# A change to a kernel

A Trainium2 kernel in Tile. Each change is traced through the code before it is run; then its result is given, and at the end why.

## The inputs

From the reference program:

~~~python
kernel_name = 'mk_conv_attn_hybrid_d2_conv_nchw128_043e4c'
def setup_inputs(seed: int = 0):
    np.random.seed(seed)
    _w = jnp.asarray
    def _rec_inputs():
        import jax
        import jax.numpy as jnp
        _gk = jax.random.key(seed)
        x = -0.0005207 + 1.001 * jax.random.normal(jax.random.fold_in(_gk, 1), (4, 128, 64, 64), jnp.float32)
        return x
    x = _rec_inputs()
    def _L0_conv_setup():
        import jax, jax.numpy as jnp
        import numpy as np
        B, C, H, W = (4, 128, 64, 64)
        CQ = C // 2
        key = jax.random.key(seed)
        ks = jax.random.split(key, 7)
        std = float(np.sqrt(2.0 / C))
        return {'x': jax.random.normal(ks[0], (B, C, H, W), dtype=jnp.float32), 'Wq': jax.random.normal(ks[1], (CQ, C), dtype=jnp.float32) * std, 'bq': jnp.zeros((CQ,), dtype=jnp.float32), 'Wk': jax.random.normal(ks[2], (CQ, C), dtype=jnp.float32) * std, 'bk': jnp.zeros((CQ,), dtype=jnp.float32), 'Wv': jax.random.normal(ks[3], (C, C), dtype=jnp.float32) * std, 'bv': jnp.zeros((C,), dtype=jnp.float32)}
    _L0_conv_all = _L0_conv_setup()
    _L0_conv_in = {k: v for k, v in _L0_conv_all.items() if k in ('Wq', 'bq', 'Wk', 'bk', 'Wv', 'bv', )}
    del _L0_conv_all
    def _L1_attn_setup():
        import jax, jax.numpy as jnp
        import numpy as np
        B, T, C = (4, 4096, 128)
        key = jax.random.key(seed)
        k1, k2, k3, k4 = jax.random.split(key, 4)
        x = jax.random.normal(k1, (B, T, C), dtype=jnp.float32)
        s = 1.0 / np.sqrt(C)
        Wq = jax.random.normal(k2, (C, C), dtype=jnp.float32) * s
        Wk = jax.random.normal(k3, (C, C), dtype=jnp.float32) * s
        Wv = jax.random.normal(k4, (C, C), dtype=jnp.float32) * s
        return {'x': x, 'Wq': Wq, 'Wk': Wk, 'Wv': Wv}
    _L1_attn_all = _L1_attn_setup()
    _L1_attn_in = {k: v for k, v in _L1_attn_all.items() if k in ('Wq', 'Wk', 'Wv', )}
    del _L1_attn_all
    def _L1_ffn_setup():
        import jax, jax.numpy as jnp
        import numpy as np
        BN_EPS = 1e-05
        key = jax.random.key(seed)
        k1, k2, k3 = jax.random.split(key, 3)
        B, T, I, H = (64, 2048, 128, 128)
        x = jax.random.normal(k1, (B, T, I), dtype=jnp.float32)
        W = jax.random.normal(k2, (H, I), dtype=jnp.float32) * (1.0 / np.sqrt(I))
        V = jnp.linalg.qr(jax.random.normal(k3, (H, H), dtype=jnp.float32))[0]
        gamma = jnp.ones((H,), dtype=jnp.float32)
        beta = jnp.zeros((H,), dtype=jnp.float32)
        return {'x': x, 'W': W, 'V': V, 'gamma': gamma, 'beta': beta}
    _L1_ffn_all = _L1_ffn_setup()
    _L1_ffn_in = {k: v for k, v in _L1_ffn_all.items() if k in ('W', 'V', 'gamma', 'beta', )}
    del _L1_ffn_all
    return {
        "x": x,
        "L0_conv_Wq": _L0_conv_in["Wq"],
        "L0_conv_bq": _L0_conv_in["bq"],
        "L0_conv_Wk": _L0_conv_in["Wk"],
        "L0_conv_bk": _L0_conv_in["bk"],
        "L0_conv_Wv": _L0_conv_in["Wv"],
        "L0_conv_bv": _L0_conv_in["bv"],
        "L1_attn_Wq": _L1_attn_in["Wq"],
        "L1_attn_Wk": _L1_attn_in["Wk"],
        "L1_attn_Wv": _L1_attn_in["Wv"],
        "L1_ffn_W": _L1_ffn_in["W"],
        "L1_ffn_V": _L1_ffn_in["V"],
        "L1_ffn_gamma": _L1_ffn_in["gamma"],
        "L1_ffn_beta": _L1_ffn_in["beta"],
    }
~~~

## The kernel

This version passes the check below. Parts that the changes do not touch are left out, as marked.

~~~python
from contextlib import ExitStack
import concourse.bass as bass
import concourse.tile as tile
from concourse import mybir
from concourse.bass import ds, ts
from concourse.masks import make_identity
from concourse._compat import with_exitstack
F32 = mybir.dt.float32
AF = mybir.ActivationFunctionType
ALU = mybir.AluOpType
AX = mybir.AxisListType
PSUM = bass.MemoryType.PSUM
P = 128
QT = 512
NEG = -1.0e30
NSBUF = 18
TS = 128
@with_exitstack
def general_kernel(
    ctx: ExitStack,
    tc: tile.TileContext,
    x: bass.AP,
# ... lines 23 to 26 left out
):
    nc = tc.nc
    B, C, N = x.shape
    CQ = w0q.shape[1]
    NQ = N // QT
    G = 4
    assert C == P and 2 * CQ == P and N % QT == 0
    const = ctx.enter_context(tc.tile_pool(name="const", bufs=1))
    xpool = ctx.enter_context(tc.tile_pool(name="xres", bufs=1))
    X = xpool.tile([P, B, N], F32, name="X")
# ... lines 37 to 40 left out
    def load(src, shape, name):
        t = const.tile(shape, F32, name=name)
        nc.scalar.dma_start(out=t, in_=src)
        return t
    W0q = const.tile([P, 2, CQ], F32, name="W0q")
    W0k = const.tile([P, 2, CQ], F32, name="W0k")
    B0q = const.tile([P, 1], F32, name="B0q")
    B0k = const.tile([P, 1], F32, name="B0k")
# ... lines 49 to 54 left out
    B0v = const.tile([P, C], F32, name="B0v")
# ... lines 56 to 59 left out
    FW = load(fw, [P, C], "FW")
    FV = load(fv, [P, C], "FV")
    Fgamma = load(fgamma, [P, 1], "Fgamma")
    Fbeta = load(fbeta, [P, 1], "Fbeta")
    ident = const.tile([P, P], F32, name="ident")
    make_identity(nc, ident)
    ones = const.tile([P, P], F32, name="ones")
    nc.gpsimd.memset(ones, 1.0)
    mean_col = const.tile([P, 1], F32, name="mean_col")
    nc.gpsimd.memset(mean_col, 1.0 / C)
    mhalf = const.tile([P, 4], F32, name="mhalf")
    nc.gpsimd.memset(mhalf, -0.5)
    center = const.tile([P, P], F32, name="center")
    nc.gpsimd.tensor_scalar(center, ident, -1.0 / C, None, ALU.add)
    group = const.tile([P, P // G, G], F32, name="group")
# ... lines 75 to 80 left out
    mask = const.tile([P, 2, 2 * P], F32, name="mask")
# ... lines 82 to 86 left out
    def spread(cols, tmp, psum, name):
        diag = tmp.tile([P, 4, P], F32, tag="tmp", name=f"diag_{name}")
        nc.vector.tensor_tensor(
            diag,
            ident.unsqueeze(1).to_broadcast([P, 4, P]),
            cols.unsqueeze(2).to_broadcast([P, 4, P]),
            ALU.mult,
        )
        ps = psum.tile([P, QT], F32, tag="m", name=f"spread_{name}")
        nc.tensor.matmul(ps, lhsT=ones, rhs=diag.rearrange("p j i -> p (j i)"), start=True, stop=True)
        return ps
    def rsqrt(dst, src, eps, n):
        nc.vector.tensor_scalar(dst, src, eps, None, ALU.add)
        nc.gpsimd.tensor_tensor(dst, dst, mhalf[:, :n], ALU.pow)
    def layernorm(src, eps, tmp, small, psum, name, result):
        pc = psum.tile([P, QT], F32, tag="m", name=f"pc_{name}")
        nc.tensor.matmul(pc, lhsT=center, rhs=src, start=True, stop=True)
        xc = tmp.tile([P, QT], F32, tag="tmp", name=f"xc_{name}")
        nc.scalar.copy(xc, pc)
        sq = tmp.tile([P, QT], F32, tag="tmp", name=f"sq_{name}")
        nc.gpsimd.tensor_tensor(sq, xc, xc, ALU.mult)
        yield
        pv = psum.tile([P, 4], F32, tag="m", name=f"pv_{name}")
        for j in range(4):
            nc.tensor.matmul(pv[:, j : j + 1], lhsT=sq[:, ts(j, P)], rhs=mean_col, start=True, stop=True)
        rstd = small.tile([P, 4], F32, tag="rstd", name=f"rstd_{name}")
# ... lines 113 to 115 left out
        xn = tmp.tile([P, QT], F32, tag="xn", name=f"xn_{name}", bufs=2)
# ... lines 117 to 119 left out
    with ExitStack() as actx:
        kv = actx.enter_context(tc.tile_pool(name="kv", bufs=1))
        qp = actx.enter_context(tc.tile_pool(name="qp", bufs=3))
        sp = actx.enter_context(tc.tile_pool(name="sp", bufs=NSBUF))
        acc1 = actx.enter_context(tc.tile_pool(name="acc1", bufs=1))
        tmp = actx.enter_context(tc.tile_pool(name="tmp", bufs=4))
        small = actx.enter_context(tc.tile_pool(name="small", bufs=2))
        ps_pair = actx.enter_context(tc.tile_pool(name="ps_pair", bufs=2, space=PSUM))
        ps_av = actx.enter_context(tc.tile_pool(name="ps_av", bufs=2, space=PSUM))
        ps_m = actx.enter_context(tc.tile_pool(name="ps_m", bufs=2, space=PSUM))
        def project_v(V, xn, c, w, bias, name):
            pv = ps_m.tile([P, 4, C], F32, tag="m", name=f"pv_{name}")
            for j in range(4):
                nc.tensor.matmul(pv[:, j, :], lhsT=xn[:, ts(j, P)], rhs=w, start=True, stop=True)
            dst = V[:, 4 * c : 4 * c + 4, :]
            if bias is None:
                nc.vector.tensor_copy(dst, pv)
            else:
                nc.vector.tensor_tensor(dst, pv, bias.unsqueeze(1).to_broadcast([P, 4, C]), ALU.add)
        def attend(b, K, V, prepare, causal, scale, name):
            units = []
            for c in range(NQ):
                n = 2 * (c + 1) if causal else N // (2 * P)
                units += [(c, u, n) for u in range(n)]
            q, st, scores = {}, {}, {}
            gen = {}
            def advance(c, whole=False):
                if c >= NQ:
                    return
                if c not in gen:
                    q[c] = []
                    gen[c] = prepare(c, q[c])
                for _ in gen[c]:
                    if not whole:
                        return
            def first_col(c, u):
                return 2 * P * (u - 2 * c) if causal and u >= 2 * c else None
            def score(i):
                c, u, n = units[i]
                if u == 0:
                    advance(c, whole=True)
                    st[c] = {"mx": acc1.tile([P, 2, QT], F32, tag="mx", name=f"mx_{name}_{c}")}
# ... lines 162 to 164 left out
                ps = ps_pair.tile([P, 2, QT], F32, tag="pair", name=f"ps_{name}_{i}")
                for h in range(2):
                    rows = slice(0, P) if causal else ds(h * CQ, CQ)
                    nc.tensor.matmul(
                        ps[:, h, c0:], lhsT=K[rows, ts(2 * u + h, P)], rhs=Q[rows, c0:],
# ... lines 170 to 174 left out
                s = sp.tile([P, 2, QT], F32, tag="s", name=f"s_{name}_{i}")
# ... lines 176 to 178 left out
                else:
                    nc.vector.tensor_tensor(mx[:, :, c0:], ps[:, :, c0:], mx[:, :, c0:], ALU.max)
                scores[i] = s
                if u == n - 1:
                    m = tmp.tile([P, QT], F32, tag="tmp", name=f"m_{name}_{c}")
                    nc.vector.tensor_tensor(m, mx[:, 0, :], mx[:, 1, :], ALU.max)
                    st[c]["m"] = m
                else:
                    advance(c + 1)
            def maximum(c):
                pt = ps_m.tile([P, 4, P], F32, tag="m", name=f"pt_{name}_{c}")
                for j in range(4):
                    nc.tensor.transpose(pt[:, j, :], st[c]["m"][:, ts(j, P)], ident)
                m4 = small.tile([P, 4], F32, tag="m4", name=f"m4_{name}_{c}")
                nc.vector.tensor_reduce(m4, pt, AX.X, ALU.max)
                pm = spread(m4, tmp, ps_m, f"m_{name}_{c}")
                mb = acc1.tile([P, QT], F32, tag="mb", name=f"mb_{name}_{c}", bufs=2)
                nc.scalar.copy(mb, pm)
                st[c]["mb"] = mb
            def product(i):
                c, u, n = units[i]
                if u == 0:
                    st[c]["av"] = ps_av.tile([P, QT], F32, tag="av", name=f"av_{name}_{c}")
                    st[c]["sum"] = acc1.tile([P, 2, QT], F32, tag="sum", name=f"sum_{name}_{c}")
# ... lines 203 to 214 left out
                for h in range(2):
                    nc.tensor.matmul(
                        av[:, c0:], lhsT=V[:, 2 * u + h, :], rhs=s[:, h, :],
                        start=u == 0 and h == 0, stop=u == n - 1 and h == 1,
                    )
            def finish(c):
                av, total = st[c]["av"], st[c]["sum"]
                pz = ps_m.tile([P, 4], F32, tag="m", name=f"pz_{name}_{c}")
# ... lines 223 to 228 left out
                z4 = small.tile([P, 4], F32, tag="z4", name=f"z4_{name}_{c}")
# ... lines 230 to 232 left out
                r = tmp.tile([P, QT], F32, tag="tmp", name=f"r_{name}_{c}")
# ... lines 234 to 241 left out
            def step_endings():
                for g in list(ending):
                    if next(g, "done") == "done":
                        ending.remove(g)
            while i2 < len(units):
                c2 = units[i2][0]
                ahead = i1 < len(units) and i1 - i2 < NSBUF and units[i1][0] <= c2 + 1
                if ahead:
                    score(i1)
                    c, u, n = units[i1]
                    i1 += 1
                    if u == 0 and c > 0 and "mb" not in st[c - 1]:
                        maximum(c - 1)
                if not ahead or i1 - i2 >= NSBUF or i1 == len(units):
                    if "mb" not in st[c2]:
                        maximum(c2)
                    product(i2)
                    c, u, n = units[i2]
                    i2 += 1
                    step_endings()
# ... lines 262 to 265 left out
        for b in range(B):
            stats = small.tile([P, NQ, 6], F32, tag="stats", name=f"stats_{b}", bufs=2)
            for c in range(NQ):
                nc.vector.bn_stats(stats[:, c, :], X[:, b, ts(c, QT)])
            mv = small.tile([P, 2], F32, tag="mv", name=f"mv_{b}")
            nc.vector.bn_aggr(mv, stats.rearrange("p c s -> p (c s)"))
            gmat = group.rearrange("p a g -> p (a g)")
            pg = ps_m.tile([P, 2], F32, tag="m", name=f"pg_{b}")
            nc.tensor.matmul(pg, lhsT=gmat, rhs=mv, start=True, stop=True)
            gmv = small.tile([P, 2], F32, tag="gmv", name=f"gmv_{b}")
            nc.vector.tensor_copy(gmv, pg)
            dev = small.tile([P, 1], F32, tag="dev", name=f"dev_{b}")
            nc.vector.tensor_tensor(dev, mv[:, 0:1], gmv[:, 0:1], ALU.subtract)
            nc.vector.tensor_tensor(dev, dev, dev, ALU.mult)
            pd = ps_m.tile([P, 1], F32, tag="m", name=f"pd_{b}")
            nc.tensor.matmul(pd, lhsT=gmat, rhs=dev, start=True, stop=True)
            nc.vector.tensor_tensor(gmv[:, 1:2], pd, gmv[:, 1:2], ALU.add)
            grs = small.tile([P, 1], F32, tag="grs", name=f"grs_{b}")
            rsqrt(grs, gmv[:, 1:2], 1e-5, 1)
            def groupnorm(c, name):
                xn = tmp.tile([P, QT], F32, tag="xn", name=f"gn_{name}", bufs=2)
                nc.vector.tensor_scalar(xn, X[:, b, ts(c, QT)], gmv[:, 0:1], grs, ALU.subtract, ALU.mult)
                return xn
            K = kv.tile([P, N], F32, tag="K", name=f"K0_{b}")
            V = kv.tile([P, N // P, C], F32, tag="V", name=f"V0_{b}")
            for c in range(NQ):
                xn = groupnorm(c, f"kv_{b}_{c}")
                pk = ps_pair.tile([P, 2, QT], F32, tag="pair", name=f"pk0_{b}_{c}")
# ... lines 294 to 298 left out
            def prepare0(c, into):
                xn = groupnorm(c, f"q_{b}_{c}")
                yield
                pq = ps_pair.tile([P, 2, QT], F32, tag="pair", name=f"pq0_{b}_{c}")
                nc.tensor.matmul(
                    pq[:, 0, :], lhsT=W0q.rearrange("p h o -> p (h o)"), rhs=xn, start=True, stop=True
                )
                Q = qp.tile([P, QT], F32, tag="q", name=f"q0_{b}_{c}")
                nc.scalar.activation(Q, pq[:, 0, :], AF.Identity, bias=B0q)
                into.append(Q)
                yield
            attend(b, K, V, prepare0, False, 1.0, f"0_{b}")
            K = kv.tile([P, N], F32, tag="K", name=f"K1_{b}")
            V = kv.tile([P, N // P, C], F32, tag="V", name=f"V1_{b}")
            def prepare1(c, into):
# ... lines 314 to 316 left out
                pqk = ps_pair.tile([P, 2, QT], F32, tag="pair", name=f"pqk1_{b}_{c}")
                nc.tensor.matmul(pqk[:, 0, :], lhsT=W1q, rhs=xn, start=True, stop=True)
                nc.tensor.matmul(pqk[:, 1, :], lhsT=W1k, rhs=xn, start=True, stop=True)
                Q = qp.tile([P, QT], F32, tag="q", name=f"q1_{b}_{c}")
# ... lines 321 to 327 left out
    with ExitStack() as fctx:
        wxp = fctx.enter_context(tc.tile_pool(name="wx", bufs=1))
        tmp = fctx.enter_context(tc.tile_pool(name="ftmp", bufs=6))
        small = fctx.enter_context(tc.tile_pool(name="fsmall", bufs=4))
        yp = fctx.enter_context(tc.tile_pool(name="y", bufs=3))
        ps_m = fctx.enter_context(tc.tile_pool(name="fps_m", bufs=4, space=PSUM))
        ps_w = fctx.enter_context(tc.tile_pool(name="fps_w", bufs=2, space=PSUM))
        ps_y = fctx.enter_context(tc.tile_pool(name="fps_y", bufs=2, space=PSUM))
        WX = wxp.tile([P, N, B], F32, name="WX")
        stats = wxp.tile([P, B * NQ, 6], F32, name="fstats")
        def wx_steps(b, c):
            got = []
            yield from layernorm(X[:, b, ts(c, QT)], 1e-5, tmp, small, ps_m, f"f_{b}_{c}", got)
            pw = ps_w.tile([P, QT], F32, tag="w", name=f"pw_{b}_{c}")
            nc.tensor.matmul(pw, lhsT=FW, rhs=got[0], start=True, stop=True)
            nc.scalar.copy(WX[:, ts(c, QT), b], pw)
            nc.vector.bn_stats(stats[:, b * NQ + c, :], pw)
            yield
        running = []
        for b in range(B):
            for c in range(NQ):
                running.append(wx_steps(b, c))
                running = [g for g in running if next(g, "done") != "done"]
        while running:
            running = [g for g in running if next(g, "done") != "done"]
        mv = small.tile([P, 2], F32, tag="mv", name="fmv")
        nc.vector.bn_aggr(mv, stats.rearrange("p c s -> p (c s)"))
        gain = small.tile([P, 1], F32, tag="gain", name="fgain")
        rsqrt(gain, mv[:, 1:2], 1e-5, 1)
        nc.vector.tensor_tensor(gain, gain, Fgamma, ALU.mult)
        y0 = wxp.tile([P, B], F32, name="y0")
        nc.vector.memset(y0, 0.0)
        NCH = N // TS
        def seed(i):
            w = tmp.tile([P, TS, B], F32, tag="tmp", name=f"wn_{i}")
            nc.vector.tensor_scalar(w, WX[:, ts(i, TS), :], mv[:, 0:1], gain, ALU.subtract, ALU.mult)
            ps = ps_y.tile([P, TS, B], F32, tag="y", name=f"py_{i}")
            nc.tensor.matmul(
                ps.rearrange("p t b -> p (t b)"), lhsT=ident, rhs=w.rearrange("p t b -> p (t b)"),
                start=True, stop=False, skip_group_check=True,
            )
            return ps
        ps = seed(0)
        last = y0
        for i in range(NCH):
            Y = yp.tile([P, TS, B], F32, tag="Y", name=f"Y_{i}")
            following = None
            for s in range(TS):
                nc.tensor.matmul(
                    ps[:, s, :], lhsT=FV, rhs=last, start=False, stop=s == TS - 1, skip_group_check=True
                )
                nc.scalar.activation(Y[:, s, :], ps[:, s, :], AF.Sigmoid, bias=Fbeta)
                last = Y[:, s, :]
                if s == TS // 2 and i + 1 < NCH:
                    following = seed(i + 1)
            dst = X[:, :, ts(i, TS)]
            nc.vector.tensor_tensor(dst, dst, Y.rearrange("p t b -> p b t"), ALU.add)
            nc.sync.dma_start(out=out[:, :, ts(i, TS)].rearrange("b p t -> p b t"), in_=dst)
            ps = following
SHIFT0 = 60.0
GUARD = 2.0**40
CHUNK = (16, 16, 32, 32)
WARM = 12
F32R = mybir.dt.float32r
I32 = mybir.dt.int32
HIGH = -4096
SAME = 2.0e-6
LAST = 384
@with_exitstack
def fast_kernel(
    ctx: ExitStack,
    tc: tile.TileContext,
    x: bass.AP,
    w0q: bass.AP, b0q: bass.AP, w0k: bass.AP, b0k: bass.AP, w0v: bass.AP, b0v: bass.AP,
    w1q: bass.AP, w1k: bass.AP, w1v: bass.AP,
    fw: bass.AP, fv: bass.AP, fgamma: bass.AP, fbeta: bass.AP,
    out: bass.AP, wrong,
):
    nc = tc.nc
    B, C, N = x.shape
    CQ = w0q.shape[1]
    NQ = N // QT
    NB = N // P
    NP = N // (2 * P)
    NC = [N // ch for ch in CHUNK]
    G = 4
    assert C == P and 2 * CQ == P and N % QT == 0 and B == 4
    const = ctx.enter_context(tc.tile_pool(name="const", bufs=1))
    xpool = ctx.enter_context(tc.tile_pool(name="xres", bufs=1))
    wxpool = ctx.enter_context(tc.tile_pool(name="wx", bufs=1))
    X, X2 = {}, {}
    def load_x(b, behind=None):
        X[b] = xpool.tile([P, N], F32, tag=f"X{b % 2}", name=f"X{b}")
        if behind is not None:
            nc.gpsimd.tensor_copy(X[b].rearrange("p (h n) -> p h n", h=8)[:, :, 0], behind)
        for h in range(8):
            eng = nc.scalar if b == 0 and h % 2 else nc.sync
            eng.dma_start(out=X[b][:, ts(h, N // 8)], in_=x[b, :, ts(h, N // 8)])
    load_x(0)
    dram = ctx.enter_context(tc.tile_pool(name="dram", bufs=1, space=bass.MemoryType.DRAM))
    kept = [dram.tile([P, N], F32, name=f"kept{b}") for b in range(B - 1)]
    def load(src, shape, name):
        t = const.tile(shape, F32, name=name)
        nc.scalar.dma_start(out=t, in_=src)
        return t
    W0qk = const.tile([P, 2, CQ], F32, name="W0qk")
    B0qk = const.tile([P, 1], F32, name="B0qk")
    for h, (w, c) in enumerate(((w0q, b0q), (w0k, b0k))):
        nc.scalar.dma_start(out=W0qk[:, h, :], in_=w)
        nc.scalar.dma_start(out=B0qk[ds(h * CQ, CQ), :], in_=c)
    W1q = load(w1q, [P, C], "W1q")
    W1k = load(w1k, [P, C], "W1k")
    W0v = load(w0v, [P, C], "W0v")
    W1v = load(w1v, [P, C], "W1v")
    B0v = load(b0v.rearrange("a c -> c a"), [P, 1], "B0v")
    FW = load(fw, [P, C], "FW")
    FV = load(fv, [P, C], "FV")
    Fgamma = load(fgamma, [P, 1], "Fgamma")
    Fbeta = load(fbeta, [P, 1], "Fbeta")
    ident = const.tile([P, P], F32, name="ident")
    make_identity(nc, ident)
    mhalf = const.tile([P, 4], F32, name="mhalf")
    nc.gpsimd.memset(mhalf, -0.5)
    shift = const.tile([P, 1], F32, name="shift")
    nc.gpsimd.memset(shift, -SHIFT0)
    zero = const.tile([P, 1], F32, name="zero")
    nc.gpsimd.memset(zero, 0.0)
    group = const.tile([P, P // G, G], F32, name="group")
    nc.gpsimd.memset(group, 1.0 / G)
    for base, sign in ((0, 1), (G - 1, -1)):
        nc.gpsimd.affine_select(
            out=group, in_=group, pattern=[[-sign * G, P // G], [0, G]], base=base,
            channel_multiplier=sign, compare_op=ALU.is_ge, fill=0.0,
        )
    stats_f = const.tile([P, B * NQ, 6], F32, name="fstats")
    M1 = const.tile([P, P], F32, name="M1")
    FWc = const.tile([P, P], F32, name="FWc")
    WX = [wxpool.tile([P, CHUNK[b], NC[b]], F32, name=f"WX{b}") for b in range(2)]
    WXp = wxpool.tile([P, 2, CHUNK[2], NC[2]], F32, name="WXp")
    WX += [WXp[:, 0], WXp[:, 1]]
    nil = const.tile([P, P], F32R, name="nil")
    nc.gpsimd.memset(nil.bitcast(F32), 0.0)
    def rsqrt(dst, src, eps, n):
        nc.vector.tensor_scalar(dst, src, eps, None, ALU.add)
        nc.gpsimd.tensor_tensor(dst, dst, mhalf[:, :n], ALU.pow)
    with ExitStack() as actx:
        kv = actx.enter_context(tc.tile_pool(name="kv", bufs=1))
        qp = actx.enter_context(tc.tile_pool(name="qp", bufs=2))
        sp = actx.enter_context(tc.tile_pool(name="sp", bufs=3))
        acc = actx.enter_context(tc.tile_pool(name="acc", bufs=1))
        tmp = actx.enter_context(tc.tile_pool(name="tmp", bufs=1))
        small = actx.enter_context(tc.tile_pool(name="small", bufs=2))
        ps_pair = actx.enter_context(tc.tile_pool(name="ps_pair", bufs=2, space=PSUM))
        ps_av = actx.enter_context(tc.tile_pool(name="ps_av", bufs=2, space=PSUM))
        ps_m = actx.enter_context(tc.tile_pool(name="ps_m", bufs=2, space=PSUM))
        def misc(name):
            return ps_m.tile([P, QT], F32, tag="m", name=name)
        gn, K0, QR, V0, V1, Q, R1, wt = {}, {}, {}, {}, {}, {}, {}, {}
        def center(dst, src, n):
            m = small.tile([P, n], F32, tag="cm", name="cm")
            nc.vector.tensor_reduce(m, src, AX.X, ALU.add)
            nc.vector.tensor_scalar(m, m, 1.0 / P, None, ALU.mult)
            for k in range(n):
                nc.vector.tensor_scalar(dst[:, k, :], src[:, k, :], m[:, k : k + 1], None, ALU.subtract)
        def merge1():
# ... lines 493 to 496 left out
            wm = tmp.tile([P, 3, P], F32, tag="a", name="wm")
# ... lines 498 to 507 left out
        def gn_stats(b):
            stats = small.tile([P, NQ, 6], F32, tag="stats", name=f"stats_{b}")
# ... lines 510 to 513 left out
            mv = small.tile([P, 2], F32, tag="mv", name=f"mv_{b}")
# ... lines 515 to 519 left out
            gmv = small.tile([P, 2], F32, tag="gmv", name=f"gmv_{b}")
            nc.vector.tensor_copy(gmv, pg[:, 0:2])
            dev = small.tile([P, 1], F32, tag="dev", name=f"dev_{b}")
# ... lines 523 to 528 left out
            grs = small.tile([P, 1], F32, tag="grs", name=f"grs_{b}")
# ... lines 530 to 532 left out
        def keys0(b, c):
            if c == 0:
                K0[b] = kv.tile([P, N], F32R, tag="K0", name=f"K0_{b}")
                QR[b] = kv.tile([P, N // 2], F32, tag="QR", name=f"QR_{b}")
                V0[b] = WX[B - 1].rearrange("p l s -> p (l s)").rearrange("p (n c) -> p n c", c=C)
            xn = tmp.tile([P, QT], F32, tag="x", name=f"xg_{b}_{c}", bufs=2)
# ... lines 539 to 545 left out
            k = tmp.tile([P, QT], F32, tag="k", name=f"k_{b}_{c}")
            low, up = slice(0, CQ), slice(CQ, P)
            nc.scalar.activation(k[up, :], pk[up, :], AF.Identity, bias=B0qk[up, :])
            half, col = divmod(c, NQ // 2)
# ... lines 550 to 553 left out
            high = tmp.tile([P, QT], F32, tag="h", name=f"kh_{b}_{c}", bufs=2)
# ... lines 555 to 563 left out
        def query0(b, c):
            half, col = divmod(c, NQ // 2)
            rows = ds(half * CQ, CQ)
            src = QR[b][rows, ts(col, QT)]
            high = tmp.tile([P, QT], F32, tag="h", name=f"qh_{b}_{c}", bufs=2)
            nc.vector.tensor_scalar(high[rows, :].bitcast(I32), src.bitcast(I32), HIGH, None, ALU.bitwise_and)
            q = qp.tile([P, 2, QT], F32R, tag="q", name=f"q0_{b}_{c}")
            for h in range(2):
                nc.scalar.copy(q[ds(h * CQ, CQ), h, :], high[rows, :])
                nc.vector.tensor_tensor(q[ds((1 - h) * CQ, CQ), h, :], src, high[rows, :], ALU.subtract)
            Q[b, 0, c] = q
            yield
        def deviations(src, eps, name):
# ... lines 577 to 580 left out
            stats = small.tile([P, 4, 6], F32, tag="lst", name=f"lst_{name}")
            mv = small.tile([P, 4, 2], F32, tag="lmv", name=f"lmv_{name}")
# ... lines 583 to 586 left out
            rstd = small.tile([P, 4], F32, tag="rstd", name=f"rstd_{name}")
            rsqrt(rstd[:, :n], mv[:, :n, 1], eps, n)
            return pt, mv, rstd[:, :n]
        def spread(r, name):
            n = r.shape[-1]
            g = small.tile([P, 4, 4], F32, tag="g", name=f"g_{name}")
# ... lines 593 to 596 left out
            rb = tmp.tile([P, QT], F32, tag="r", name=f"rb_{name}", bufs=2)[:, : n * P]
# ... lines 598 to 602 left out
        def prepare1(b, c):
            if c == 0:
                V1[b] = kv.tile([P, NB, C], F32, tag="V1", name=f"V1_{b}")
                R1[b] = small.tile([P, NB], F32, tag="R1", name=f"R1_{b}")
            pt, mv, rstd = deviations(X[b][:, ts(c, QT)], 1e-5, f"1_{b}_{c}")
            nc.gpsimd.tensor_copy(R1[b][:, ts(c, 4)], rstd)
            for j in range(4):
                nc.vector.tensor_scalar(
                    V1[b][:, 4 * c + j, :], pt[:, ts(j, P)], mv[:, j, 0:1], rstd[:, j : j + 1],
                    ALU.subtract, ALU.mult,
                )
            yield
        def query1(b, c):
            rb = spread(R1[b][:, ts(c, 4)], f"1_{b}_{c}")
            pq = misc(f"pq1_{b}_{c}")
            nc.tensor.matmul(pq, lhsT=M1, rhs=X[b][:, ts(c, QT)], start=True, stop=True)
            q = qp.tile([P, 2, QT], F32, tag="q", name=f"q1_{b}_{c}")[:, 0, :]
            nc.vector.scalar_tensor_tensor(q, pq, float(C) ** -0.5, rb, ALU.mult, ALU.mult)
            Q[b, 1, c] = q
            yield
        def ffn(b, c, off, w):
            name = f"f_{b}_{c}_{off}"
            cols = ds(c * QT + off, w)
            src = X2[b][:, cols]
            if b < len(kept):
                nc.sync.dma_start(out=kept[b][:, cols], in_=src)
            yield
            _, _, rstd = deviations(src, 1e-5, name)
            yield
            rb = spread(rstd, name)
            pw = misc(f"pw_{name}")[:, :w]
            nc.tensor.matmul(pw, lhsT=FWc, rhs=src, start=True, stop=True)
            if off == 0:
                wt[b, c] = tmp.tile([P, QT], F32, tag="w", name=f"w_{name}")
            part = wt[b, c][:, ds(off, w)]
            nc.vector.tensor_tensor(part, pw, rb, ALU.mult)
            nc.scalar.copy(
                WX[b][:, :, ds((c * QT + off) // CHUNK[b], w // CHUNK[b])].rearrange("p l s -> p s l"),
                part.rearrange("p (s l) -> p s l", l=CHUNK[b]),
            )
            if off + w == QT:
                nc.vector.bn_stats(stats_f[:, b * NQ + c, :], wt.pop((b, c)))
            yield
        def finish(b, layer, c, off, w, av, total):
            name = f"{layer}_{b}_{c}_{off}"
            k = w // 32
            t = tmp.tile([P, QT], F32, tag="a", name=f"t_{name}")[:, :w]
            nc.vector.tensor_tensor(t, total[:, 0, :w], total[:, 1, :w], ALU.add)
            tt = tmp.tile([P, QT], F32, tag="b", name=f"tt_{name}")[:, :w]
            nc.vector.transpose(tt, t)
            part = small.tile([P, 16], F32, tag="part", name=f"part_{name}")
            nc.vector.tensor_reduce(part[:, :k], tt.rearrange("p (k j) -> p k j", j=32), AX.X, ALU.add)
            yield
            side = small.tile([32, 4, 16], F32, tag="side", name=f"side_{name}")
            for q in range(4):
                nc.vector.tensor_copy(side[:, q, :k], part[ds(32 * q, 32), :k])
            z = small.tile([P, 16], F32, tag="z", name=f"z_{name}")
            nc.vector.tensor_reduce(z[0:32, :k], side[:, :, :k].rearrange("j q k -> j k q"), AX.X, ALU.add)
            nc.vector.reciprocal(z[0:32, :k], z[0:32, :k])
            for q in range(1, 4):
                nc.vector.tensor_copy(z[ds(32 * q, 32), :k], z[0:32, :k])
            rb = tmp.tile([P, 16, 32], F32, tag="a", name=f"rb_{name}")[:, :k, :]
            nc.vector.transpose(rb, z[:, :k].unsqueeze(2).to_broadcast([P, k, 32]))
            o = tmp.tile([P, QT], F32, tag="b", name=f"o_{name}")[:, :w]
            nc.vector.scalar_tensor_tensor(
                o, rb.rearrange("p k j -> p (k j)"), GUARD, av[:, :w], ALU.mult, ALU.mult
            )
            for _ in range(2 if w == QT else 5):
                yield
            po = misc(f"po_{name}")[:, :w]
            nc.tensor.matmul(po, lhsT=W1v if layer else W0v, rhs=o, start=True, stop=True)
            cols = ds(c * QT + off, w)
            xt = X[b][:, cols]
            if layer and c == 0:
                X2[b] = xpool.tile([P, N], F32, tag="X2", name=f"X2_{b}")
            dst = X2[b][:, cols] if layer else xt
            nc.vector.scalar_tensor_tensor(dst, po, 1.0 / GUARD, xt, ALU.mult, ALU.add)
            yield
        units = []
        for b in range(B):
            for layer in range(2):
                for c in range(NQ):
                    parts = [(0, LAST), (LAST, QT - LAST)] if (b, layer, c) == (B - 1, 1, NQ - 1) else [(0, QT)]
                    for off, w in parts:
                        n = (c * QT + off + w) // (2 * P) if layer else NP
                        units += [(b, layer, c, off, w, u, n) for u in range(n)]
        todo, ends, made = [], [], {}
        def put(key, g):
            made[key] = g
            todo.append(key)
        def whole(key):
            for _ in made[key]:
                pass
            done(key)
        def done(key):
            if key in todo:
                todo.remove(key)
            if key in ends:
                ends.remove(key)
                _, b, layer, c, off, w = key
                if layer == 0:
                    put(("p1", b, c), prepare1(b, c))
                else:
                    put(("f", b, c, off), ffn(b, c, off, w))
        def begin_tile(b, layer, c):
            if layer == 0:
                if c == 0 and b:
                    for k in range(NQ):
                        whole(("k0", b, k))
                    put(("q0", b, 0), query0(b, 0))
                if c == 1 and b == 0:
                    put(("m1",), merge1())
                if c == 3 and 0 < b < B - 1:
                    for k in range(NQ):
                        whole(("f", b - 1, k, 0))
                    load_x(b + 1)
                if c == (5 if b else 2) and b + 1 < B:
                    put(("gn", b + 1), gn_stats(b + 1))
                if c == NQ - 1:
                    put(("q1", b, 0), after(b, 0))
                whole(("q0", b, c))
                if c + 1 < NQ:
                    put(("q0", b, c + 1), query0(b, c + 1))
            else:
                if c == 0 and b + 1 < B:
                    whole(("gn", b + 1))
                    for k in range(NQ):
                        put(("k0", b + 1, k), keys0(b + 1, k))
                whole(("q1", b, c))
                if c + 1 < NQ:
                    todo.insert(0, ("q1", b, c + 1))
                    made["q1", b, c + 1] = after(b, c + 1)
        def after(b, c):
            for k in range(c + 1):
                whole(("e", b, 0, k, 0, QT))
                whole(("p1", b, k))
            yield from query1(b, c)
        scores, st = {}, {}
        def score(i):
            b, layer, c, off, w, u, n = units[i]
            if u == 0:
                if off == 0:
                    begin_tile(b, layer, c)
                st[b, layer, c, off] = {}
            if (b, layer, c) == (0, 0, 0) and u % 2 == 0:
                whole(("k0", 0, u // 2))
            q = Q[b, layer, c]
            j0 = 2 * u - (c * QT + off) // P if layer else -1
            ps = ps_pair.tile([P, 2, QT], F32, tag="pair", name=f"ps_{i}")
            s = sp.tile([P, 2, QT], F32, tag="s", name=f"s_{i}")
            first = [max(j0 + h, 0) * P if layer else 0 for h in range(2)]
            for h in range(2):
                lhsT = (X if layer else K0)[b][:, ts(2 * u + h, P)]
                if layer:
                    nc.tensor.matmul(
                        ps[:, h, first[h] : w], lhsT=lhsT, rhs=q[:, off + first[h] : off + w],
                        start=True, stop=True,
                    )
                    continue
                for k in range(2):
                    nc.tensor.matmul(ps[:, h, :], lhsT=lhsT, rhs=q[:, k, :], start=k == 0, stop=k == 1)
            if not layer:
                nc.scalar.activation(s, ps, AF.Exp, bias=shift)
            for h in range(2 if layer else 0):
                part = s[:, h, first[h] : w]
                scale = R1[b][:, 2 * u + h : 2 * u + h + 1]
                nc.scalar.activation(part, ps[:, h, first[h] : w], AF.Exp, scale=scale, bias=zero)
                if j0 >= 0:
                    edge = s[:, h, ds(first[h], P)]
                    nc.gpsimd.affine_select(
                        out=edge, in_=edge, pattern=[[1, P]], base=0, channel_multiplier=-1,
                        compare_op=ALU.is_ge, fill=0.0,
                    )
            scores[i] = s, first
        def product(i):
            b, layer, c, off, w, u, n = units[i]
            d = st[b, layer, c, off]
            s, first = scores.pop(i)
            if u == 0:
                d["av"] = ps_av.tile([P, QT], F32, tag="av", name=f"av_{i}")
                d["total"] = acc.tile([P, 2, QT], F32, tag="total", name=f"total_{i}")
            av, total = d["av"], d["total"]
            both = first[0] == first[1]
            if u == 0:
                if not both:
                    nc.vector.memset(total[:, 1, : first[1]], 0.0)
                for h in (slice(0, 2),) if both else range(2):
                    f = 0 if both else first[h]
                    nc.vector.tensor_copy(total[:, h, f:w], s[:, h, f:w])
            else:
                for h in (slice(0, 2),) if both else range(2):
                    f = 0 if both else first[h]
                    t = total[:, h, f:w]
                    nc.vector.tensor_tensor(t, t, s[:, h, f:w], ALU.add)
            V = V1[b] if layer else V0[b]
            for h in range(2):
                nc.tensor.matmul(
                    av[:, first[h] : w], lhsT=V[:, 2 * u + h, :], rhs=s[:, h, first[h] : w],
                    start=u == 0 and h == 0, stop=u == n - 1 and h == 1,
                )
            if (b, layer, c, u) == (0, 0, 0, 4):
                load_x(1, total[:, 0, 0:8])
            if i == len(units) - 1:
                nc.scalar.activation(small.tile([P, 1], F32, name="sig"), s[:, 1, w - 1 : w], AF.Sigmoid)
            if u == n - 1:
                for key in list(ends):
                    whole(key)
                key = ("e", b, layer, c, off, w)
                made[key] = finish(b, layer, c, off, w, av, total)
                ends.append(key)
        def step():
            for key in list(ends) + todo[:1]:
                if (key in ends or key in todo) and next(made[key], "done") == "done":
                    done(key)
        for _ in gn_stats(0):
            pass
        for k in range(NQ):
            put(("k0", 0, k), keys0(0, k))
        whole(("k0", 0, 0))
        put(("q0", 0, 0), query0(0, 0))
        for i in range(len(units) + 1):
            if i < len(units):
                score(i)
            if i:
                step()
                product(i - 1)
        while ends or todo:
            step()
    with ExitStack() as fctx:
        xback = fctx.enter_context(tc.tile_pool(name="xback", bufs=1))
        small = fctx.enter_context(tc.tile_pool(name="fsmall", bufs=1))
        ps_y = fctx.enter_context(tc.tile_pool(name="ps_y", bufs=2, space=PSUM))
        X[B - 1] = X2[B - 1]
        for b, k in enumerate(kept):
            X[b] = xpool.tile([P, N], F32, tag="X0", name="Y0") if b == 0 else xback.tile([P, N], F32, name=f"Y{b}")
            for h in range(2):
                nc.sync.dma_start(out=X[b][:, ts(h, N // 2)], in_=k[:, ts(h, N // 2)])
        mv = small.tile([P, 2], F32, name="fmv")
        nc.vector.bn_aggr(mv, stats_f.rearrange("p c s -> p (c s)"))
        gain = small.tile([P, 1], F32, name="fgain")
        rsqrt(gain, mv[:, 1:2], 1e-5, 1)
        nc.vector.tensor_tensor(gain, gain, Fgamma, ALU.mult)
        bias = small.tile([P, 1], F32, name="fbias")
        nc.vector.tensor_tensor(bias, mv[:, 0:1], gain, ALU.mult)
        nc.vector.tensor_tensor(bias, Fbeta, bias, ALU.subtract)
        chains = (((0,), 2), ((1,), 2), ((2, 3), 4))
        firstp = small.tile([P, 2, NC[2]], F32, name="firstp")
        first = [small.tile([P, NC[b]], F32, name=f"first{b}") for b in range(2)] + [firstp[:, 0], firstp[:, 1]]
        for t in (first[0], first[1], firstp):
            nc.gpsimd.memset(t, 0.5)
        steps = [list(range(ch - WARM, ch)) + list(range(ch)) for ch in CHUNK]
        where = {}
        def seed(g, k):
            bs, bl = chains[g]
            b, m = bs[0], len(bs)
            if k * bl >= len(steps[b]):
                return
            ps = where[g, k] = ps_y.tile([P, bl, m, NC[b]], F32, tag=f"y{g}", name=f"py{g}_{k}")
            if k < 2:
                flat = ps.rearrange("p j h s -> p (j h s)")
                for j in range(bl * m * NC[b] // QT):
                    nc.tensor.matmul(
                        flat[:, ts(j, QT)], lhsT=nil, rhs=nil.unsqueeze(1).to_broadcast([P, QT // P, P]),
                        start=True, stop=True,
                    )
            j0, lo = steps[b][k * bl], int(k * bl < WARM)
            src = WXp if m > 1 else WX[b].unsqueeze(1)
            nc.vector.tensor_scalar(
                ps[:, :, :, lo:].rearrange("p j h s -> p h j s"), src[:, :, j0 : j0 + bl, : NC[b] - lo],
                gain, None, ALU.mult,
            )
        def advance(g, n):
            bs, bl = chains[g]
            b = bs[0]
            if n >= len(steps[b]):
                return
            lo = int(n < WARM)
            l = steps[b][n]
            parts = [slice(h, h + 1) for h in range(2)] if n >= len(steps[0]) else [slice(0, len(bs))]
            for hs in parts:
                s0 = firstp[:, hs] if len(bs) > 1 else first[b].unsqueeze(1)
                wx = WXp[:, hs] if len(bs) > 1 else WX[b].unsqueeze(1)
                dst = s0[:, :, 1:] if lo else wx[:, :, l, :]
                y = dst if lo else s0 if n == WARM else wx[:, :, l - 1, :]
# ... lines 887 to 889 left out
        def residual(b, l, n):
            xj = X[b].rearrange("p (s l) -> p l s", l=CHUNK[b])[:, l : l + n, :]
            nc.vector.tensor_tensor(xj, xj, WX[b][:, l : l + n, :], ALU.add)
        def store(b, h):
            (nc.scalar if h and b > 1 else nc.sync).dma_start(out=out[b, :, ts(h, N // 2)], in_=X[b][:, ts(h, N // 2)])
        for k in range(2):
            for g in range(3):
                seed(g, k)
        last = len(steps[0])
        late = [(b, l) for l in range(0, CHUNK[2] - 8, 8) for b in (2, 3)]
        for n in range(len(steps[2])):
            for g in range(3):
                advance(g, n)
            if n == WARM - 1:
                for t in (first[0][:, 0:1], first[1][:, 0:1], firstp[:, :, 0:1]):
                    nc.vector.memset(t, 0.0)
            for g, (_, bl) in enumerate(chains):
                if (n + 1) % bl == 0:
                    seed(g, (n + 1) // bl + 1)
            if WARM < n < last and (n + 1) % 4 == 0:
                for b in range(2):
                    residual(b, n - WARM - 3, 4)
                if n == last - 1:
                    for b in range(2):
                        for h in range(2):
                            store(b, h)
            elif n >= last and late and WARM + late[0][1] + 8 <= n:
                residual(*late.pop(0), 8)
        for b, l in late:
# ... lines 919 to 925 left out
        ones = small.tile([P, P], F32, name="ones")
        nc.vector.memset(ones, 1.0)
        ok = small.tile([P, sum(NC)], F32, name="ok")
        nc.gpsimd.memset(ok, 0.0)
        for b in range(B):
            at = sum(NC[:b])
            nc.vector.tensor_tensor(
                ok[:, at + 1 : at + NC[b]], first[b][:, 1:], WX[b][:, CHUNK[b] - 1, : NC[b] - 1], ALU.subtract
            )
        nc.vector.tensor_tensor(ok, ok, ok, ALU.mult)
        nc.vector.tensor_scalar(ok, ok, SAME * SAME, None, ALU.is_le)
        good = small.tile([P, 2], F32, name="good")
        nc.vector.tensor_reduce(good[:, 0:1], ok, AX.X, ALU.min)
        fin = small.tile([P, 1], F32, name="fin")
        nc.vector.tensor_scalar(fin, bias, 0.0, 0.0, ALU.mult, ALU.is_equal)
        nc.vector.tensor_tensor(good[:, 0:1], good[:, 0:1], fin, ALU.mult)
        pf = ps_y.tile([P, 2, 1, NC[0]], F32, tag="y0", name="pflag")[:, 0, 0, :]
# ... lines 943 to 945 left out
def hybrid_kernel(tc: tile.TileContext, *args):
    nc = tc.nc
    with tc.tile_pool(name="verdict", bufs=1) as pool:
        wrong = pool.tile([1, 1], mybir.dt.int32, name="wrong")
        fast_kernel(tc, *args, wrong)
        again = nc.values_load(wrong[0:1, 0:1], min_val=0, max_val=1)
        with tc.If(again > 0):
            general_kernel(tc, *args)
# ... lines 954 to 956 left out
):
# ... lines 958 to 961 left out
    B, C, H, W = x.shape
    def mat(a):
        return np.ascontiguousarray(np.asarray(a).T)
    def col(a):
        return np.ascontiguousarray(np.asarray(a).reshape(-1, 1))
# ... lines 967 to 976 left out
    args = [
        nc.dram_tensor(f"in_{n}", a.shape, mybir.dt.from_np(a.dtype), kind="ExternalInput").ap()
        for n, a in ins.items()
    ]
    args.append(nc.dram_tensor("out", (B, C, H * W), F32, kind="ExternalOutput").ap())
# ... lines 982 to 986 left out
~~~

## The check

Each version is built for the chip and then run in the instruction-level simulator with its race detector on. The run must end, and the outputs must be finite and agree with the reference within bounds. A version can fail by a data race, a semaphore race, a deadlock, NaN or inf, wrong values, a read of memory that it has not written, or a refusal by the build. The simulator fills memory that was never written with NaN and refuses most reads of bytes that still belong to an earlier tile. Tile gives a tile its slot at its first write; tiles of one tag take their slots in the order in which the code first writes them, while other ready work may be reordered; a deadlock over slots is found when the kernel is built. The race detector takes semaphore waits and drains, with what follows from them, as order. Queue order serves between TensorE's matmuls and transposes, except in the row-tile case below; on another engine it does not order a compute instruction's write after an earlier compute instruction's read, whatever the distance. It also counts as data races, when nothing orders them, two engines on one PSUM bank and 32-partition quadrant, reads included; two matmuls from different row tiles of one tiling mode into one bank and quadrant; and two Pool instructions in which different Q7 cores both read or both write the same 16 partitions, the cores being counted from each operand's start partition. A wait on an engine's compute instruction covers its earlier compute instructions. Most reads of SBUF or PSUM bytes last written under another tensor's name are refused, padding included.

## Change 1, to the kernel above

~~~diff
--- before.py
+++ after.py
@@ -408,7 +408,6 @@
     CQ = w0q.shape[1]
     NQ = N // QT
     NB = N // P
-    NP = N // (2 * P)
     NC = [N // ch for ch in CHUNK]
     G = 4
     assert C == P and 2 * CQ == P and N % QT == 0 and B == 4
@@ -684,8 +683,8 @@
                 for c in range(NQ):
                     parts = [(0, LAST), (LAST, QT - LAST)] if (b, layer, c) == (B - 1, 1, NQ - 1) else [(0, QT)]
                     for off, w in parts:
-                        n = (c * QT + off + w) // (2 * P) if layer else NP
-                        units += [(b, layer, c, off, w, u, n) for u in range(n)]
+                        n = (c * QT + off + w) // P if layer else NB
+                        units += [(b, layer, c, off, w, u, n) for u in range((n + 1) // 2)]
         todo, ends, made = [], [], {}
         def put(key, g):
             made[key] = g
@@ -750,8 +749,8 @@
             j0 = 2 * u - (c * QT + off) // P if layer else -1
             ps = ps_pair.tile([P, 2, QT], F32, tag="pair", name=f"ps_{i}")
             s = sp.tile([P, 2, QT], F32, tag="s", name=f"s_{i}")
-            first = [max(j0 + h, 0) * P if layer else 0 for h in range(2)]
-            for h in range(2):
+            first = [max(j0 + h, 0) * P if layer else 0 for h in range(min(2, n - 2 * u))]
+            for h in range(len(first)):
                 lhsT = (X if layer else K0)[b][:, ts(2 * u + h, P)]
                 if layer:
                     nc.tensor.matmul(
@@ -763,11 +762,11 @@
                     nc.tensor.matmul(ps[:, h, :], lhsT=lhsT, rhs=q[:, k, :], start=k == 0, stop=k == 1)
             if not layer:
                 nc.scalar.activation(s, ps, AF.Exp, bias=shift)
-            for h in range(2 if layer else 0):
+            for h in range(len(first) if layer else 0):
                 part = s[:, h, first[h] : w]
                 scale = R1[b][:, 2 * u + h : 2 * u + h + 1]
                 nc.scalar.activation(part, ps[:, h, first[h] : w], AF.Exp, scale=scale, bias=zero)
-                if j0 >= 0:
+                if j0 + h >= 0:
                     edge = s[:, h, ds(first[h], P)]
                     nc.gpsimd.affine_select(
                         out=edge, in_=edge, pattern=[[1, P]], base=0, channel_multiplier=-1,
@@ -782,29 +781,30 @@
                 d["av"] = ps_av.tile([P, QT], F32, tag="av", name=f"av_{i}")
                 d["total"] = acc.tile([P, 2, QT], F32, tag="total", name=f"total_{i}")
             av, total = d["av"], d["total"]
-            both = first[0] == first[1]
+            both = first[0] == first[-1]
+            halves = (slice(0, len(first)),) if both else range(2)
             if u == 0:
                 if not both:
                     nc.vector.memset(total[:, 1, : first[1]], 0.0)
-                for h in (slice(0, 2),) if both else range(2):
+                for h in halves:
                     f = 0 if both else first[h]
                     nc.vector.tensor_copy(total[:, h, f:w], s[:, h, f:w])
             else:
-                for h in (slice(0, 2),) if both else range(2):
+                for h in halves:
                     f = 0 if both else first[h]
                     t = total[:, h, f:w]
                     nc.vector.tensor_tensor(t, t, s[:, h, f:w], ALU.add)
             V = V1[b] if layer else V0[b]
-            for h in range(2):
+            for h in range(len(first)):
                 nc.tensor.matmul(
                     av[:, first[h] : w], lhsT=V[:, 2 * u + h, :], rhs=s[:, h, first[h] : w],
-                    start=u == 0 and h == 0, stop=u == n - 1 and h == 1,
+                    start=u == 0 and h == 0, stop=2 * u + h == n - 1,
                 )
             if (b, layer, c, u) == (0, 0, 0, 4):
                 load_x(1, total[:, 0, 0:8])
             if i == len(units) - 1:
                 nc.scalar.activation(small.tile([P, 1], F32, name="sig"), s[:, 1, w - 1 : w], AF.Sigmoid)
-            if u == n - 1:
+            if 2 * u + len(first) == n:
                 for key in list(ends):
                     whole(key)
                 key = ("e", b, layer, c, off, w)
~~~

### Trace

1. The hunks, in order.
- Hunk 1 removes `NP`; its one printed use in `fast_kernel` is the `n =` line.
- Hunk 2 makes `n` count 128-key blocks instead of pairs; `u` runs over `(n + 1) // 2`. It touches the list `units` and so the number of "pair" and "s" tiles.
- Hunk 3 gives `first` length `min(2, n - 2 * u)`; the score matmuls into `ps[:, h]` follow `len(first)`.
- Hunk 4 makes the Exp loop follow `len(first)`; the mask test becomes `j0 + h >= 0`. It touches `s` and the Pool `affine_select`.
- Hunk 5 changes `both`, adds `halves`, and alters the `av` matmul loop, its `stop`, and the test that creates `finish`. The `sig` read `s[:, 1, w - 1 : w]` is kept as it was.

2. Counts. N = 4096, QT = 512, NQ = 8, NB = 32, LAST = 384.
- Layer 0: `n` = 32, 16 units, the same as the old NP = 16. At u = 15, n − 2u = 2, so `len(first)` = 2 throughout.
- Layer 1, whole tile: n = 4(c + 1), giving 2(c + 1) units, as before (c = 0: 2; c = 7: 16). `n` is even, so `len(first)` is always 2.
- Split tile (b = 3, layer 1, c = 7), part (0, 384): 3584 + 384 = 3968. Old n = 3968 // 256 = 15 pairs, blocks 0 to 29. New n = 31, 16 units; u = 15 has n − 30 = 1, so `len(first)` = 1, block 30.
- Part (384, 128): 4096 // 128 = 32, 16 units, all of length 2.

3. The old count for part (0, 384) disagrees with causal attention: queries 3840 to 3967 need key block 30, which the old code never scored. In part (384, 128) the old code had j0 = 30 − 31 = −1 at u = 15, so `j0 >= 0` was false and diagonal block 31 stayed unmasked. The old fast path therefore differed from causal attention in the last 256 tokens of batch 3. How it passed (tolerance or the `wrong` flag, lines 943 to 945 left out) is not shown. The change adds block 30 and the mask; what follows tests these for safety.

4. Whole tiles. In layer 1, (c·512)//128 = 4c, so j0 = 2u − 4c is even. Then j0 + h ≥ 0 for h in {0, 1} holds exactly when j0 ≥ 0, since j0 = −2 gives −2 and −1. In layer 0 the mask loop has zero trips. `first[-1]` equals `first[1]`, `halves` equals the old tuple, `2u + h == n − 1` falls on the last u with h = 1, and `2u + 2 == n` on the last u. At c = 0, u = 0: first = [0, 128], `both` false, memset and copies as before. The instruction stream for these tiles is unchanged.

5. Part (0, 384), w = 384, j0 = 2u − 28.
- u = 0: first = [0, 0], `tensor_copy(total[:, 0:2, 0:384], ...)` writes both halves.
- u = 13: j0 = −2, first = [0, 0], no mask.
- u = 14: first = [0, 128]; masks on `s[:, 0, 0:128]` and `s[:, 1, 128:256]`, as before.
- u = 15: j0 = 2, first = [256]. The matmul writes `ps[:, 0, 256:384]` with `lhsT = X[3][:, ts(30, P)]` and `rhs = q[:, 256:384]`. Exp writes `s[:, 0, 256:384]` with scale `R1[3][:, 30:31]`; the mask covers `ds(256, 128)`, the diagonal.

6. Does `product` at u = 15 read only what was written? `both = first[0] == first[-1]` is true, because the list has one element. So `halves = (slice(0, 1),)` and `f = 0 if both else first[h]` gives f = 0, not 256. The branch for u > 0 runs:
`t = total[:, h, f:w]`
`nc.vector.tensor_tensor(t, t, s[:, h, f:w], ALU.add)`
This reads `s[:, 0:1, 0:384]`.

7. Who writes `s[:, 0, 0:256]` of this tile? The tile is new: `s = sp.tile([P, 2, QT], F32, tag="s", name=f"s_{i}")`. Its writers in `score` are the layer-0 Exp, skipped by `if not layer`; `part = s[:, h, first[h] : w]`, columns 256 to 383; and the `edge` select on the same columns. No line writes columns 0 to 255 of half 0. The pool `sp` has 3 slots, so these bytes were last written as `s_{i-3}` (u = 12, first = [0, 0], columns 0 to 383). The check refuses most reads of bytes last written under another tensor's name. The read covers 256 such columns on all 128 partitions, on every schedule. In the old code `both` was true only where first = [0, 0], which made f = 0 right; the one-element list breaks that link.

8. Is anything met before that read? The operands of step 5 are written: `after(3, 7)` completes `("p1", b, k)` for k up to 7, so `R1[3][:, 28:32]` and `V1[3][:, 28:32]` exist before the tile's first score. The Exp reads only the PSUM columns the matmul wrote, within one bank. Could the build stop it? The operands `total[:, 0:1, 0:384]` and `s[:, 0:1, 0:384]` have equal shape, lie in SBUF and start on partition 0; the tile has been written in part, so it holds a slot. No pool or tag grows. The extra unit takes one more "pair" and one more "s" tile, each freed by its Exp and its product as for any unit, so no slot cycle is added.

9. The `av` matmul at u = 15 writes `av[:, 256:384]` from `s[:, 0, 256:384]` and `V[:, 30, :]`, with `start` false. The Trainium skill, "PSUM — Partial Sum Buffer", states that such a matmul adds where the written-bit is set; the `start` matmul at u = 0 wrote columns 0 to 383, so it accumulates. `stop` holds at 30 == 30, and `2 * 15 + 1 == 31` creates `finish` once.

10. Part (384, 128), w = 128, j0 = 2u − 31. For u = 0 to 14 first = [0, 0] and no mask applies (j0 + 1 ≤ −2). At u = 15, j0 = −1, first = [0, 0]; h = 1 now masks `s[:, 1, 0:128]`, the diagonal block 31. The select works in place on 128 partitions after the Exp, and Tile orders the later add, matmul and `sig` read behind it. The `sig` read `s[:, 1, 127:128]` is written there, since the last unit has two halves. This part is sound.

11. Were the read of step 6 allowed, the stale exponentials of block 24 would be added again to `total[:, 0, 0:256]`, giving finite wrong denominators for queries 3584 to 3839 of batch 3. That effect lies after the read itself.

12. Weighing. All tiles but the split one emit the same instructions as before. The one fault found is certain: at (3, 1, 7), off = 0, u = 15, the add into `total` reads `s[:, 0, 0:256]`, which its tile never wrote and which holds an earlier "s" tile's data. The fast kernel always runs, so the line is reached. The simulator should refuse that read before any output is compared, so the version is expected to fail with G.

Verdict before the run: it reads memory that it has not written, or goes out of bounds (chance of passing: 3 in 100).

### Result

The version read memory that it had not written, or went out of bounds.

~~~text
RuntimeError: Attempt to read data for sbuf tensor s_799_12912 (id: 1918) accessed memory that's potentially conflicting with
  - s_796_12883 (line 751, id: 1915)
~~~

## Trying a fix

Steps 6 and 7 found this fault: `s_799` is unit 784 + 15, the one-block unit; `s_796` is its slot's earlier tile, and line 751 is the `sp.tile` call. A repair must start the add at `first[0]`; the u == 0 copy shares the slip.

~~~diff
--- before.py
+++ after.py
@@ -788,9 +788,9 @@
                     nc.vector.memset(total[:, 1, : first[1]], 0.0)
                 for h in halves:
-                    f = 0 if both else first[h]
+                    f = first[0] if both else first[h]
                     nc.vector.tensor_copy(total[:, h, f:w], s[:, h, f:w])
             else:
                 for h in halves:
-                    f = 0 if both else first[h]
+                    f = first[0] if both else first[h]
                     t = total[:, h, f:w]
                     nc.vector.tensor_tensor(t, t, s[:, h, f:w], ALU.add)
~~~

At unit 799 the add covers columns 256 to 383 of half 0, all written by the Exp and the mask. Two-block units with equal starts have `first` = [0, 0], so they keep f = 0. No tile, slot or semaphore is added. Block 30 and the diagonal mask bring batch 3 closer to causal attention; the remaining risk is a fault in the final part that the refused read hid, which looks small. Chance of passing: 93 in 100.

The patched version passed the check.

The pass confirms that the add at unit 799 reads written columns; the patched version was not run on a chip. The patch cures the fault and gives up nothing of the change. The u == 0 edit mends no fault: `first[0]` is 0 at every u == 0, so "shares the slip" is too strong. "Must" is too strong as well: zeroing columns 0 to 255 of half 0 of that tile before the add would also have cured the read. The `sig` read `s[:, 1, w - 1 : w]` would need mending if the last unit had one block.

## Why change 1 failed

The deciding rule is the check's: most reads of bytes last written under another tensor's name are refused, and the add's read of `s` is one of them. Before the change the same `f` line was safe because `first` always had two elements, equal only at [0, 0]. By the code a chip would be harmed too: block 24's stale exponentials would enter the denominators of queries 3584 to 3839 twice (not run).

The trace in hindsight. Steps 6 and 7 decided it, and they hold. The failing run also bears out step 8: the build accepted the kernel and no earlier refusal came. The patched version's pass agrees with steps 9 and 10, in the simulator. Step 3's doubt about how the earlier version passed rests on left-out lines and stays open. Step 11's wrong denominators were not run.

To carry over. When a change lets a per-half list such as `first` shrink to one element, re-evaluate every flag derived from it, such as `both`, and every offset that flag hard-codes, for that short trip. Compare the columns read from the pooled tile with the columns that earlier instructions wrote under that tile's own name; here `score` writes them and `product` reads them one trip of the main loop later.
